# A change to a kernel

A Trainium2 kernel in Tile for eight cores. Each change is traced through the code before it is run; then its result is given, and at the end why.

## The inputs

From the reference program:

~~~python
kernel_name = 'mk_prb_d1_jaxref_r8_148c53'
~~~

The reference program's inputs, by name, type and shape, before any split over the cores:

~~~text
L0_attn_x: bfloat16 [8, 256, 256]
L0_attn_w_qkv: bfloat16 [768, 256]
L0_attn_b_qkv: bfloat16 [768]
L0_attn_w_o: bfloat16 [256, 256]
L0_attn_b_o: bfloat16 [256]
L0_ffn_gate_w: bfloat16 [64, 256]
L0_ffn_w_gate_up: bfloat16 [64, 352, 256]
L0_ffn_w_down: bfloat16 [64, 256, 176]
L0_ffn_ws_gate_up: bfloat16 [704, 256]
L0_ffn_ws_down: bfloat16 [256, 352]
~~~

## The kernel

This version passes the check below.

~~~python
import concourse.bass as bass
from concourse import mybir
BF = mybir.dt.bfloat16
F32 = mybir.dt.float32
ALU = mybir.AluOpType
AF = mybir.ActivationFunctionType
ET = mybir.EngineType
GROUPS = [list(range(8))]
C = 48
NSL = 8 * C
BIG = 3.0e38
def input_shard_spec():
    ax = ("core_a", "core_b", "hbm")
    return {
        "L0_attn_x": (ax, None, None),
        "L0_ffn_w_gate_up": (ax, None, None),
        "L0_ffn_w_down": (ax, None, None),
    }
def kernel(tc, ins, outs):
    from contextlib import ExitStack
    with ExitStack() as st:
        sb = st.enter_context(tc.tile_pool(name="sb", bufs=1))
        wk = st.enter_context(tc.tile_pool(name="wk", bufs=3))
        pt = st.enter_context(tc.tile_pool(name="pt", bufs=2, space=bass.MemoryType.PSUM))
        ps = st.enter_context(tc.tile_pool(name="ps", bufs=5, space=bass.MemoryType.PSUM))
        pa = st.enter_context(tc.tile_pool(name="pa", bufs=1, space=bass.MemoryType.PSUM))
        Kern(tc, ins, outs[0], sb, wk, pt, ps, pa).run()
class Kern:
    def __init__(self, tc, ins, out, sb, wk, pt, ps, pa):
        self.tc, self.nc, self.ins, self.out = tc, tc.nc, ins, out
        self.sb, self.wk, self.pt, self.ps, self.pa = sb, wk, pt, ps, pa
    def f(self):
        return self.ps.tile([128, 512], F32, name="psb", tag="b")
    def b(self):
        return self.pt.tile([128, 1024], BF, name="ptb", tag="t")
    def cp(self, eng, o, i):
        if eng is self.nc.scalar:
            eng.copy(o, i)
        else:
            eng.tensor_copy(o, i)
    def tile(self, shape, dt, name):
        return self.sb.tile(shape, dt, name=name)
    def loads(self):
        nc, ins, tile = self.nc, self.ins, self.tile
        S, A = nc.sync, nc.scalar
        self.x = tile([128, 2, 256], BF, "x")
        S.dma_start(out=self.x[:], in_=ins["L0_attn_x"].rearrange("o (t p) f -> p (o t) f", p=128))
        self.gw = tile([64, 256], BF, "gw")
        A.dma_start(out=self.gw[:], in_=ins["L0_ffn_gate_w"][:, :])
        self.wqkv = tile([128, 6, 256], BF, "wqkv")
        wq = ins["L0_attn_w_qkv"].rearrange("(t p) f -> p t f", p=128)
        S.dma_start(out=self.wqkv[:, 0:4], in_=wq[:, 0:4])
        wgu, wd = ins["L0_ffn_w_gate_up"], ins["L0_ffn_w_down"]
        self.wguA = tile([128, 8, 2, 256], BF, "wguA")
        self.wguB = tile([112, 8, 256], BF, "wguB")
        nc.gpsimd.memset(self.wguB[32:64], 0.0)
        self.wdn = tile([128, 8, 2, 176], BF, "wdn")
        bq = ins["L0_attn_b_qkv"]
        self.bqk16 = tile([128, 4], BF, "bqk16")
        def wpair(ep):
            e2 = slice(2 * ep, 2 * ep + 2)
            for u in range(2):
                S.dma_start(out=self.wguA[:, e2, u], in_=wgu[e2, 176 * u:176 * u + 128, :].rearrange("e p f -> p e f"))
            for u in range(2):
                S.dma_start(out=self.wguB[64 * u:64 * u + 48, e2],
                            in_=wgu[e2, 176 * u + 128:176 * u + 176, :].rearrange("e p f -> p e f"))
            S.dma_start(out=self.wdn[:, e2], in_=wd[e2].rearrange("e (p i) f -> p e i f", i=2))
        S.dma_start(out=self.bqk16[:], in_=bq[0:512].rearrange("(t p) -> p t", p=128))
        S.dma_start(out=self.wqkv[:, 4:6], in_=wq[:, 4:6])
        self.bv = tile([128, 256], BF, "bv")
        S.dma_start(out=self.bv[:], in_=bq[512:768].rearrange("(o f) -> o f", o=1).broadcast_to([128, 256]))
        wpair(0)
        self.wo = tile([128, 2, 256], BF, "wo")
        wpair(1)
        S.dma_start(out=self.wo[:], in_=ins["L0_attn_w_o"].rearrange("(p i) f -> p i f", i=2))
        wpair(2)
        wpair(3)
        self.wsg = tile([128, 6, 256], BF, "wsg")
        wsg = ins["L0_ffn_ws_gate_up"]
        S.dma_start(out=self.wsg[:, 0:5], in_=wsg[0:640].rearrange("(t p) f -> p t f", p=128))
        S.dma_start(out=self.wsg[0:64, 5], in_=wsg[640:704])
        self.wsd = tile([128, 2, 352], BF, "wsd")
        S.dma_start(out=self.wsd[:], in_=ins["L0_ffn_ws_down"].rearrange("(p i) f -> p i f", i=2))
        self.bo = tile([128, 256], BF, "bo")
        S.dma_start(out=self.bo[:], in_=ins["L0_attn_b_o"].rearrange("(o f) -> o f", o=1).broadcast_to([128, 256]))
    def consts(self):
        nc, tile = self.nc, self.tile
        P, V = nc.gpsimd, nc.vector
        self.ones = tile([128, 128], BF, "ones")
        V.memset(self.ones[:], 1.0)
        self.wz = tile([128, 512], BF, "wz")
        V.memset(self.wz[:], 0.0)
        self.ident = tile([128, 128], BF, "ident")
        P.affine_select(out=self.ident[:], in_=self.ones[:], compare_op=ALU.is_equal, fill=0.0, base=0,
                        pattern=[[-1, 128]], channel_multiplier=1)
        self.mhalf = tile([128, 2], F32, "mhalf")
        V.memset(self.mhalf[:], -0.5)
        self.Lx = tile([128, 2, 66], F32, "Lx")
        V.memset(self.Lx[:, :, 64:66], BIG)
        self.tri = tile([128, 128], BF, "tri")
        P.affine_select(out=self.tri[:], in_=self.ones[:], compare_op=ALU.is_gt, fill=0.0, base=0,
                        pattern=[[1, 128]], channel_multiplier=-1)
        self.vaug = tile([128, 2, 16, 17], BF, "vaug")
        V.memset(self.vaug[:, :, :, 16:17], 1.0)
    def consts2(self):
        nc, tile = self.nc, self.tile
        P = nc.gpsimd
        self.iota = tile([128, 2, 32, 8], BF, "iota")
        P.iota(self.iota[:, 0], pattern=[[1, 32], [0, 8]], base=-64, channel_multiplier=0,
               allow_small_or_imprecise_dtypes=True)
        P.iota(self.iota[:, 1], pattern=[[-1, 32], [0, 8]], base=-33, channel_multiplier=0,
               allow_small_or_imprecise_dtypes=True)
        pid = tile([128, 2], mybir.dt.int32, "pid")
        P.iota(pid[:], pattern=[[16, 2]], base=0, channel_multiplier=1)
        pm = tile([128, 2], mybir.dt.int32, "pmi")
        self.nc.vector.tensor_scalar(pm[:], pid[:], 16, None, ALU.bitwise_and)
        self.par = tile([128, 2], F32, "par")
        self.nc.vector.tensor_scalar(self.par[:], pm[:], 1.0 / 16.0, None, ALU.mult)
        self.thr = tile([128, 3, 64], F32, "thr")
        P.memset(self.thr[:, 0:2], 32.0)
        P.memset(self.thr[:, 2], float(C))
    def route_a(self):
        nc, tile = self.nc, self.tile
        V, A, P, T = nc.vector, nc.scalar, nc.gpsimd, nc.tensor
        warm = self.f()
        for _ in range(4):
            T.matmul(warm[:], self.ones[:], self.wz[:], start=True, stop=True)
        p1 = self.b()
        for h in range(2):
            for t in range(2):
                T.transpose(p1[:, h * 256 + t * 128:h * 256 + t * 128 + 128], self.x[:, t, h * 128:h * 128 + 128],
                            self.ident[:])
        xT = tile([128, 2, 256], BF, "xT")
        A.copy(xT[:], p1[:, 0:512].rearrange("p (a b) -> p a b", a=2))
        for h in range(2):
            T.transpose(p1[:, 512 + h * 64:512 + h * 64 + 64], self.gw[:, h * 128:h * 128 + 128], self.ident[0:64, 0:64])
        gwT = tile([128, 2, 64], BF, "gwT")
        V.tensor_copy(gwT[:], p1[:, 512:640].rearrange("p (a b) -> p a b", a=2))
        self.pl = pl = self.f()
        for h in range(2):
            T.matmul(pl[:, 128:192], self.ones[:], gwT[:, h], start=(h == 0), stop=(h == 1))
        for t in range(2):
            for h in range(2):
                T.matmul(pl[:, t * 64:t * 64 + 64], xT[:, h, t * 128:t * 128 + 128], gwT[:, h],
                         start=(h == 0), stop=(h == 1))
        st6 = tile([128, 2, 6], F32, "st6")
        mv = tile([128, 2, 2], F32, "mv")
        for t in range(2):
            V.bn_stats(st6[:, t], self.x[:, t])
        for t in range(2):
            V.bn_aggr(mv[:, t], st6[:, t])
        var2 = tile([128, 2], F32, "var2")
        V.tensor_scalar(var2[:], mv[:, :, 1], 1e-5, None, ALU.add)
        self.rstd = rstd = tile([128, 2], F32, "rstd")
        P.tensor_tensor(rstd[:], var2[:], self.mhalf[:], ALU.pow)
        self.nm = nm = tile([128, 2], F32, "nm")
        V.tensor_scalar(nm[:], mv[:, :, 0], -1.0, None, ALU.mult)
        self.sg = sg = tile([128, 64], F32, "sgs")
        V.tensor_copy(sg[:], pl[:, 128:192])
        self.v8 = v8 = tile([128, 2, 8], F32, "v8")
        for t in range(2):
            V.scalar_tensor_tensor(self.Lx[:, t, 0:64], sg[:], nm[:, t:t + 1], pl[:, t * 64:t * 64 + 64], ALU.mult, ALU.add)
            V.max(v8[:, t], self.Lx[:, t, 0:64])
        self.vm = vm = tile([128, 2], F32, "vm")
        V.tensor_copy(vm[:], v8[:, :, 0])
        V.memset(v8[:, :, 6:8], BIG)
        rep = tile([128, 2, 66], F32, "rep")
        for t in range(2):
            V.match_replace(rep[:, t], v8[:, t], self.Lx[:, t], -BIG)
        self.M = M = tile([128, 2, 64], BF, "M")
        V.tensor_tensor(M[:], rep[:, :, 0:64], self.Lx[:, :, 0:64], ALU.not_equal)
        nmr = tile([128, 2], F32, "nmr")
        V.tensor_tensor(nmr[:], nm[:], rstd[:], ALU.mult)
        self.xn = xn = tile([128, 2, 256], BF, "xn")
        for t in range(2):
            A.activation(xn[:, t], self.x[:, t], AF.Identity, bias=nmr[:, t:t + 1], scale=rstd[:, t:t + 1])
    def route_b(self):
        nc, tile = self.nc, self.tile
        V, A, P, T = nc.vector, nc.scalar, nc.gpsimd, nc.tensor
        M = self.M
        self.pp = pp = self.f()
        T.matmul(pp[:, 0:128], self.tri[:], M[:].rearrange("p t e -> p (t e)"), start=True, stop=True)
        T.matmul(pp[:, 128:256], self.ones[:], M[:].rearrange("p t e -> p (t e)"), start=True, stop=True)
        for t in range(2):
            T.matmul(pp[:, 256:320], self.ones[:], M[:, t], start=(t == 0), stop=(t == 1))
        self.posm = posm = tile([128, 2, 8, 8], BF, "posm")
        for t in range(2):
            V.scalar_tensor_tensor(posm[:, t].rearrange("p j d -> p d j"),
                                   pp[:, t * 64:t * 64 + 64].rearrange("p (d j) -> p d j", d=8),
                                   -64.0, M[:, t].rearrange("p (d j) -> p d j", d=8), ALU.add, ALU.mult)
        self.S = tile([128, 2, 8, 32, 8], BF, "S")
        self.Sw = tile([128, 2, 8, 32, 8], BF, "Sw")
    def onehot(self, jp, eng):
        js = slice(2 * jp, 2 * jp + 2)
        for t in range(2):
            eng.tensor_tensor(self.S[:, t, js], self.posm[:, t, js].unsqueeze(2).broadcast_to([128, 2, 32, 8]),
                              self.iota[:, t].unsqueeze(1).broadcast_to([128, 2, 32, 8]), ALU.is_equal)
    def onehot_w(self, jp, eng):
        js = slice(2 * jp, 2 * jp + 2)
        for t in range(2):
            eng.tensor_tensor(self.Sw[:, t, js], self.S[:, t, js],
                              self.W[:, t, js].unsqueeze(2).broadcast_to([128, 2, 32, 8]), ALU.mult)
    def weights(self):
        nc, tile = self.nc, self.tile
        V, A = nc.vector, nc.scalar
        E = tile([128, 2, 64], F32, "E")
        Z = tile([128, 2], F32, "Z")
        sm = tile([128, 2], F32, "sm")
        nb = tile([128, 2], F32, "nb")
        EM = tile([128, 2, 64], F32, "EM")
        V.scalar_tensor_tensor(nb[:], self.vm[:], -1.0, self.rstd[:], ALU.mult, ALU.mult)
        for t in range(2):
            A.activation(E[:, t], self.Lx[:, t, 0:64], AF.Exp, bias=nb[:, t:t + 1], scale=self.rstd[:, t:t + 1],
                         accum_out=Z[:, t:t + 1])
        over = tile([128, 3, 64], F32, "over")
        V.tensor_tensor(over[:], self.pp[:, 128:320].rearrange("p (a b) -> p a b", a=3), self.thr[:], ALU.is_gt)
        self.ovf = tile([128, 1], F32, "ovf")
        V.reduce_max(self.ovf[:], over[:].rearrange("p a b -> p (a b)"), axis=mybir.AxisListType.X)
        for t in range(2):
            V.scalar_tensor_tensor(EM[:, t], E[:, t], 0.0, self.M[:, t], ALU.add, ALU.mult, accum_out=sm[:, t:t + 1])
        den = tile([128, 2], F32, "den")
        V.scalar_tensor_tensor(den[:], Z[:], 1e-20, sm[:], ALU.mult, ALU.add)
        self.rden = tile([128, 2], F32, "rden")
        V.reciprocal(self.rden[:], den[:])
        self.W = tile([128, 2, 8, 8], BF, "W")
        for t in range(2):
            V.tensor_scalar(self.W[:, t].rearrange("p j d -> p d j"), EM[:, t].rearrange("p (d j) -> p d j", d=8),
                            self.rden[:, t:t + 1], None, ALU.mult)
    def gather(self, jp, cc, engs):
        T = self.nc.tensor
        for jj in range(2):
            j = 2 * jp + jj
            for h in range(2):
                pg = self.f()
                for t in range(2):
                    T.matmul(pg[:, t * 128:t * 128 + 256], self.xn[:, t, h * 128:h * 128 + 128],
                             self.S[:, t, j].rearrange("p c d -> p (c d)"), start=(t == 0), stop=(t == 1),
                             skip_group_check=True)
                self.cp(engs[2 * jj + h], self.xs[:, jp, :, h, jj, :].rearrange("p d c -> p c d"),
                        pg[:, 0:NSL].rearrange("p (c d) -> p c d", c=C))
        inc = cc.remote_dma_broadcast_einops(
            self.xr[:, jp].rearrange("p r h j c -> p r (h j c)"), self.xs[:, jp].rearrange("p d h j c -> p d (h j c)"),
            remote_sem=cc.sems[jp], rearrange="R p S f -> S p R f")
        cc.wait_inc(cc.sems[jp], inc, acquire=[self.xr[:, jp]])
    def qkv_w(self, part):
        T, V = self.nc.tensor, self.nc.vector
        if part == 0:
            self.wqkT = self.tile([128, 2, 512], BF, "wqkT")
            self.wvT = self.tile([128, 2, 256], BF, "wvT")
            p1 = self.b()
            for h in range(2):
                for e in range(4):
                    T.transpose(p1[:, h * 512 + e * 128:h * 512 + e * 128 + 128], self.wqkv[:, e, h * 128:h * 128 + 128],
                                self.ident[:])
            V.tensor_copy(self.wqkT[:].rearrange("p a b -> p (a b)"), p1[:])
        else:
            p1 = self.b()
            for h in range(2):
                for e in range(2):
                    T.transpose(p1[:, h * 256 + e * 128:h * 256 + e * 128 + 128],
                                self.wqkv[:, 4 + e, h * 128:h * 128 + 128], self.ident[:])
            V.tensor_copy(self.wvT[:].rearrange("p a b -> p (a b)"), p1[:, 0:512])
    def xn_t(self):
        T, V = self.nc.tensor, self.nc.vector
        p1 = self.b()
        for h in range(2):
            for t in range(2):
                T.transpose(p1[:, h * 256 + t * 128:h * 256 + t * 128 + 128], self.xn[:, t, h * 128:h * 128 + 128],
                            self.ident[:])
        self.xnT = self.tile([128, 2, 256], BF, "xnT")
        V.tensor_copy(self.xnT[:], p1[:, 0:512].rearrange("p (a b) -> p a b", a=2))
    def qk_prep(self):
        V = self.nc.vector
        self.bqk = self.tile([128, 4], F32, "bqk")
        V.tensor_copy(self.bqk[:], self.bqk16[:])
        self.qT = self.tile([128, 2, 2, 256], BF, "qT")
        self.kT = self.tile([128, 2, 256], BF, "kT")
    def qk(self, g):
        T, V = self.nc.tensor, self.nc.vector
        pq = self.f()
        for w in range(2):
            c0 = w * 256 + g * 128
            for h in range(2):
                T.matmul(pq[:, w * 256:w * 256 + 256], self.wqkT[:, h, c0:c0 + 128], self.xnT[:, h],
                         start=(h == 0), stop=(h == 1))
        V.tensor_scalar(self.kT[:, g], pq[:, 256:512], self.bqk[:, 2 + g:3 + g], None, ALU.add)
        for par in range(2):
            V.tensor_scalar(self.qT[:, par, g], pq[:, 0:256], self.bqk[:, g:g + 1], self.par[:, 1 - par:2 - par],
                            ALU.add, ALU.mult)
    def vproj(self):
        T, V = self.nc.tensor, self.nc.vector
        for t in range(2):
            pv = self.f()
            for h in range(2):
                T.matmul(pv[:, 0:256], self.xnT[:, h, t * 128:t * 128 + 128], self.wvT[:, h], start=(h == 0), stop=(h == 1))
            V.tensor_tensor(self.vaug[:, t, :, 0:16], pv[:, 0:256].rearrange("p (g d) -> p g d", d=16),
                            self.bv[:].rearrange("p (g d) -> p g d", d=16), ALU.add)
    def scores(self, g, par):
        T, A = self.nc.tensor, self.nc.scalar
        if g == 0 and par == 0:
            self.probs = self.tile([128, 16, 2, 256], BF, "probs")
        sps = [self.f() for _ in range(4)]
        for k in range(2):
            for i in range(4):
                r = slice(32 * i, 32 * i + 32)
                T.matmul(sps[i][:, k * 256:k * 256 + 256], self.kT[r, g, k * 128:k * 128 + 128], self.qT[r, par, g, :],
                         start=True, stop=True)
        for i in range(4):
            A.activation(self.probs[:, 8 * g + 2 * i + par].rearrange("p k q -> p (k q)"), sps[i][:], AF.Exp, scale=0.25)
    def pv(self):
        T, V = self.nc.tensor, self.nc.vector
        self.at = at = self.tile([128, 2, 16, 16], BF, "at")
        for q in range(2):
            po = self.f()
            for g in range(16):
                for k in range(2):
                    T.matmul(po[:, g * 17:g * 17 + 17], self.probs[:, g, k, q * 128:q * 128 + 128], self.vaug[:, k, g],
                             start=(k == 0), stop=(k == 1))
            rec = self.wk.tile([128, 16], F32, name="rec")
            pov = po[:, 0:272].rearrange("p (g d) -> p g d", d=17)
            V.reciprocal(rec[:], pov[:, :, 16])
            V.tensor_tensor(at[:, q], pov[:, :, 0:16], rec[:].unsqueeze(2).broadcast_to([128, 16, 16]), ALU.mult)
    def attn_out(self):
        T, V = self.nc.tensor, self.nc.vector
        woT = self.tile([128, 2, 256], BF, "woT")
        p1 = self.b()
        for k in range(2):
            for o in range(2):
                T.transpose(p1[:, k * 256 + o * 128:k * 256 + o * 128 + 128], self.wo[:, o, k * 128:k * 128 + 128], self.ident[:])
        V.tensor_copy(woT[:], p1[:, 0:512].rearrange("p (a b) -> p a b", a=2))
        atT = self.tile([128, 2, 256], BF, "atT")
        p1 = self.b()
        for k in range(2):
            for q in range(2):
                T.transpose(p1[:, k * 256 + q * 128:k * 256 + q * 128 + 128],
                            self.at[:, q].rearrange("p g d -> p (g d)")[:, k * 128:k * 128 + 128], self.ident[:])
        V.tensor_copy(atT[:], p1[:, 0:512].rearrange("p (a b) -> p a b", a=2))
        self.acc = acc = self.pa.tile([128, 2, 2, 128], F32, name="acc")
        for t in range(2):
            T.matmul(acc[:, t], self.ident[:], self.x[:, t].rearrange("p (q i) -> p i q", i=2),
                     start=(t == 0), stop=False, skip_group_check=True)
        for t in range(2):
            for k in range(2):
                T.matmul(acc[:, t].rearrange("p a b -> p (a b)"), atT[:, k, t * 128:t * 128 + 128], woT[:, k],
                         start=False, stop=False, skip_group_check=True)
    def exp_w(self, e, ea, eb):
        T = self.nc.tensor
        p1 = self.b()
        for h in range(2):
            for u in range(2):
                T.transpose(p1[:, h * 384 + u * 128:h * 384 + u * 128 + 128], self.wguA[:, e, u, h * 128:h * 128 + 128],
                            self.ident[:])
            T.transpose(p1[:, h * 384 + 256:h * 384 + 368], self.wguB[:, e, h * 128:h * 128 + 128], self.ident[0:112, 0:112])
        self.cp(ea, self.wguT[:, e, :, 0:368], p1[:, 0:768].rearrange("p (a b) -> p a b", a=2)[:, :, 0:368])
        p1 = self.b()
        for i in range(2):
            T.transpose(p1[:, i * 128:i * 128 + 128], self.wdn[:, e, i, 0:128], self.ident[:])
            T.transpose(p1[0:48, 256 + i * 128:256 + i * 128 + 128], self.wdn[:, e, i, 128:176], self.ident[:])
        self.cp(eb, self.wdT[:, e, 0], p1[:, 0:256])
        self.cp(eb, self.wdT[0:48, e, 1], p1[0:48, 256:512])
    def shared_w(self):
        T, V = self.nc.tensor, self.nc.vector
        self.wsgT = self.tile([128, 2, 704], BF, "wsgT")
        for h in range(2):
            p1 = self.b()
            for e in range(6):
                n = 128 if e < 5 else 64
                T.transpose(p1[:, e * 128:e * 128 + n], self.wsg[0:n, e, h * 128:h * 128 + 128], self.ident[0:n, 0:n])
            V.tensor_copy(self.wsgT[:, h], p1[:, 0:704])
        self.wsdT = self.tile([128, 3, 256], BF, "wsdT")
        p1 = self.b()
        for m in range(3):
            n = 128 if m < 2 else 96
            for i in range(2):
                T.transpose(p1[0:n, m * 256 + i * 128:m * 256 + i * 128 + 128], self.wsd[:, i, m * 128:m * 128 + n], self.ident[:])
        V.tensor_copy(self.wsdT[:, 0:2], p1[:, 0:512].rearrange("p (a b) -> p a b", a=2))
        V.tensor_copy(self.wsdT[0:96, 2], p1[0:96, 512:768])
    def shared(self):
        T, V, A = self.nc.tensor, self.nc.vector, self.nc.scalar
        acts = self.tile([128, 3, 256], BF, "acts")
        for m in range(3):
            n = 128 if m < 2 else 96
            pm = self.f()
            for u in range(2):
                for h in range(2):
                    c0 = u * 352 + m * 128
                    T.matmul(pm[0:n, u * 256:u * 256 + 256], self.wsgT[:, h, c0:c0 + n], self.xnT[:, h],
                             start=(h == 0), stop=(h == 1))
            sil = self.wk.tile([128, NSL], BF, name="sil")
            A.activation(sil[0:n, 0:256], pm[0:n, 0:256], AF.Silu)
            V.tensor_tensor(acts[0:n, m], sil[0:n, 0:256], pm[0:n, 256:512], ALU.mult)
        for t in range(2):
            for m in range(3):
                n = 128 if m < 2 else 96
                T.matmul(self.acc[:, t].rearrange("p a b -> p (a b)"), acts[0:n, m, t * 128:t * 128 + 128], self.wsdT[0:n, m],
                         start=False, stop=False, skip_group_check=True)
    def comb_t(self, j):
        T, V = self.nc.tensor, self.nc.vector
        p1 = self.b()
        for t in range(2):
            for k in range(2):
                T.transpose(p1[:, (t * 2 + k) * 128:(t * 2 + k) * 128 + 128],
                            self.Sw[:, t, j].rearrange("p c d -> p (c d)")[:, k * 128:k * 128 + 128], self.ident[:])
        V.tensor_copy(self.G[:, j].rearrange("p t k m -> p (t k m)"), p1[:, 0:512])
    def scatter(self, j):
        T = self.nc.tensor
        for t in range(2):
            for k in range(2):
                T.matmul(self.acc[:, t].rearrange("p a b -> p (a b)"), self.G[:, j, t, k], self.yr[:, j, t + k],
                         start=False, stop=(j == 7 and k == 1), skip_group_check=True)
    def expert(self, j, cc):
        T, V, A = self.nc.tensor, self.nc.vector, self.nc.scalar
        jp, jj = j // 2, j % 2
        pgs = [self.f() for _ in range(3)]
        for m in (0, 2, 1):
            n = 128 if m < 2 else 112
            for h in range(2):
                T.matmul(pgs[m][0:n, 0:NSL], self.wguT[:, j, h, m * 128:m * 128 + n], self.xr[:, jp, :, h, jj, :],
                         start=(h == 0), stop=(h == 1))
        wk = self.wk
        s0 = wk.tile([128, NSL], BF, name="sil")
        s1 = wk.tile([128, NSL], BF, name="sil1")
        a0 = wk.tile([128, C, 8], BF, name="a0")
        a1 = wk.tile([128, C, 8], BF, name="a1")
        A.activation(s0[:], pgs[0][:, 0:NSL], AF.Silu)
        A.activation(s1[0:48], pgs[2][0:48, 0:NSL], AF.Silu)
        V.tensor_tensor(a1[0:48], s1[0:48].rearrange("p (r c) -> p c r", r=8),
                        pgs[2][64:112, 0:NSL].rearrange("p (r c) -> p c r", r=8), ALU.mult)
        V.tensor_tensor(a0[:], s0[:].rearrange("p (r c) -> p c r", r=8),
                        pgs[1][:, 0:NSL].rearrange("p (r c) -> p c r", r=8), ALU.mult)
        return a0, a1
    def down(self, j, a, cc):
        T, V, A = self.nc.tensor, self.nc.vector, self.nc.scalar
        a0f = a[0][:].rearrange("p c r -> p (c r)")
        a1f = a[1][:].rearrange("p c r -> p (c r)")
        for k0, n, eng in ((0, 2, A), (2, 1, V)):
            py = self.f()
            for k in range(k0, k0 + n):
                o = py[:, (k - k0) * 256:(k - k0) * 256 + 256]
                T.matmul(o, a0f[:, k * 128:k * 128 + 128], self.wdT[:, j, 0], start=True, stop=False)
                T.matmul(o, a1f[0:48, k * 128:k * 128 + 128], self.wdT[0:48, j, 1], start=False, stop=True)
            self.cp(eng, self.ys[:, j, k0:k0 + n].rearrange("p a b -> p (a b)"), py[:, 0:n * 256])
        inc = cc.remote_dma_broadcast_einops(
            self.yr[:, j].rearrange("p k h -> p (k h)"), self.ys[:, j].rearrange("p k h -> p (k h)"),
            remote_sem=cc.sems[4 + j], rearrange="R (c S) f -> S (c R) f", sizes={"c": 16})
        cc.wait_inc(cc.sems[4 + j], inc, acquire=[self.yr[:, j]])
    def run(self):
        tc, nc, tile = self.tc, self.nc, self.tile
        V, A, P = nc.vector, nc.scalar, nc.gpsimd
        self.loads()
        self.consts()
        self.xs = tile([128, 4, 8, 2, 2, C], BF, "xs")
        self.xr = tile([128, 4, 8, 2, 2, C], BF, "xr")
        self.ys = tile([128, 8, 3, 256], BF, "ys")
        self.yr = tile([128, 8, 3, 256], BF, "yr")
        fin = [tile([128, 256], BF, "fin%d" % t) for t in range(2)]
        every = [tile([128, 8, 256], BF, "every%d" % t) for t in range(2)]
        self.wguT = tile([128, 8, 2, 384], BF, "wguT")
        self.wdT = tile([128, 8, 2, 256], BF, "wdT")
        self.G = tile([128, 8, 2, 2, 128], BF, "G")
        with tc.collective(replica_groups=GROUPS, sems=14,
                           shared_outs=[self.xr[:], self.yr[:], every[0][:], every[1][:]]) as cc:
            with tc.manual_schedule(engines={ET.PE}):
                self.consts2()
                self.route_a()
                self.qkv_w(0)
                self.xn_t()
                self.qk_prep()
                self.qk(0)
                self.qk(1)
                self.route_b()
                self.onehot(0, V)
                self.scores(0, 0)
                self.exp_w(0, V, V)
                self.gather(0, cc, (V, V, V, V))
                self.onehot(1, V)
                self.scores(0, 1)
                self.qkv_w(1)
                self.vproj()
                self.weights()
                self.gather(1, cc, (V, V, V, V))
                self.exp_w(1, V, V)
                self.onehot(2, V)
                self.scores(1, 0)
                self.exp_w(2, V, V)
                self.onehot(3, V)
                self.scores(1, 1)
                self.gather(2, cc, (V, A, V, A))
                self.exp_w(3, V, V)
                self.gather(3, cc, (V, A, V, A))
                self.pv()
                self.shared_w()
                self.attn_out()
                self.shared()
                for jp in range(4):
                    self.onehot_w(jp, P)
                pend = None
                for j in range(8):
                    if j + 4 < 8:
                        self.exp_w(j + 4, V, A)
                    a = self.expert(j, cc)
                    if pend is not None:
                        self.down(pend[0], pend[1], cc)
                    pend = (j, a)
                    self.comb_t(j)
                    if j >= 3:
                        self.scatter(j - 3)
                self.down(7, pend[1], cc)
                for j in (5, 6, 7):
                    self.scatter(j)
            o = self.out.rearrange("b (t p) f -> t p b f", p=128)
            for t in range(2):
                V.tensor_tensor(fin[t][:].rearrange("p (q i) -> p i q", i=2), self.acc[:, t],
                                self.bo[:].rearrange("p (q i) -> p i q", i=2), ALU.add)
                inc = cc.remote_dma_broadcast_einops(every[t][:], fin[t][:], remote_sem=cc.sems[12 + t],
                                                     repeat="R p f -> S p R f")
                cc.wait_inc(cc.sems[12 + t], inc, acquire=[every[t][:]])
                nc.sync.dma_start(out=o[t], in_=every[t][:])
~~~

## The check

Each version is built for the chip and then run in the instruction-level simulator with its race detector on. The run must end, and the outputs must be finite and agree with the reference within bounds. A version can fail by a data race, a semaphore race, a deadlock, NaN or inf, wrong values, a read of memory that it has not written, or a refusal by the build. The simulator fills memory that was never written with NaN and refuses most reads of bytes that still belong to an earlier tile. Tile gives a tile its slot at its first write; tiles of one tag take their slots in the order in which the code first writes them, while other ready work may be reordered; a deadlock over slots is found when the kernel is built.

## Change 1, to the kernel above

~~~diff
--- before.py
+++ after.py
@@ -13,8 +13,6 @@
     ax = ("core_a", "core_b", "hbm")
     return {
         "L0_attn_x": (ax, None, None),
-        "L0_ffn_w_gate_up": (ax, None, None),
-        "L0_ffn_w_down": (ax, None, None),
     }
 def kernel(tc, ins, outs):
     from contextlib import ExitStack
@@ -49,40 +47,41 @@
         A.dma_start(out=self.gw[:], in_=ins["L0_ffn_gate_w"][:, :])
         self.wqkv = tile([128, 6, 256], BF, "wqkv")
         wq = ins["L0_attn_w_qkv"].rearrange("(t p) f -> p t f", p=128)
-        S.dma_start(out=self.wqkv[:, 0:4], in_=wq[:, 0:4])
-        wgu, wd = ins["L0_ffn_w_gate_up"], ins["L0_ffn_w_down"]
-        self.wguA = tile([128, 8, 2, 256], BF, "wguA")
-        self.wguB = tile([112, 8, 256], BF, "wguB")
-        nc.gpsimd.memset(self.wguB[32:64], 0.0)
-        self.wdn = tile([128, 8, 2, 176], BF, "wdn")
+        S.dma_start(out=self.wqkv[:], in_=wq)
         bq = ins["L0_attn_b_qkv"]
         self.bqk16 = tile([128, 4], BF, "bqk16")
-        def wpair(ep):
-            e2 = slice(2 * ep, 2 * ep + 2)
-            for u in range(2):
-                S.dma_start(out=self.wguA[:, e2, u], in_=wgu[e2, 176 * u:176 * u + 128, :].rearrange("e p f -> p e f"))
-            for u in range(2):
-                S.dma_start(out=self.wguB[64 * u:64 * u + 48, e2],
-                            in_=wgu[e2, 176 * u + 128:176 * u + 176, :].rearrange("e p f -> p e f"))
-            S.dma_start(out=self.wdn[:, e2], in_=wd[e2].rearrange("e (p i) f -> p e i f", i=2))
-        S.dma_start(out=self.bqk16[:], in_=bq[0:512].rearrange("(t p) -> p t", p=128))
-        S.dma_start(out=self.wqkv[:, 4:6], in_=wq[:, 4:6])
-        self.bv = tile([128, 256], BF, "bv")
-        S.dma_start(out=self.bv[:], in_=bq[512:768].rearrange("(o f) -> o f", o=1).broadcast_to([128, 256]))
-        wpair(0)
-        self.wo = tile([128, 2, 256], BF, "wo")
-        wpair(1)
-        S.dma_start(out=self.wo[:], in_=ins["L0_attn_w_o"].rearrange("(p i) f -> p i f", i=2))
-        wpair(2)
-        wpair(3)
+        A.dma_start(out=self.bqk16[:], in_=bq[0:512].rearrange("(t p) -> p t", p=128))
+        self.wgu = ins["L0_ffn_w_gate_up"].rearrange("e (u r) f -> r e u f", u=2)
+        self.wd = ins["L0_ffn_w_down"].rearrange("e (p i) f -> p e i f", i=2)
+        self.wguA = tile([112, 8, 2, 256], BF, "wguA")
+        self.wguB = tile([128, 8, 256], BF, "wguB")
+        self.wdn = tile([128, 8, 2, 176], BF, "wdn")
+        base = S.partition_id() * 8
+        for ep in range(4):
+            self.load_pair(base, ep)
+            if ep == 0:
+                self.bv = tile([128, 256], BF, "bv")
+                S.dma_start(out=self.bv[:], in_=bq[512:768].rearrange("(o f) -> o f", o=1).broadcast_to([128, 256]))
+            if ep == 1:
+                self.wo = tile([128, 2, 256], BF, "wo")
+                S.dma_start(out=self.wo[:], in_=ins["L0_attn_w_o"].rearrange("(p i) f -> p i f", i=2))
         self.wsg = tile([128, 6, 256], BF, "wsg")
         wsg = ins["L0_ffn_ws_gate_up"]
         S.dma_start(out=self.wsg[:, 0:5], in_=wsg[0:640].rearrange("(t p) f -> p t f", p=128))
-        S.dma_start(out=self.wsg[0:64, 5], in_=wsg[640:704])
+        S.dma_start(out=self.wsg[:, 5], in_=wsg[576:704])
         self.wsd = tile([128, 2, 352], BF, "wsd")
         S.dma_start(out=self.wsd[:], in_=ins["L0_ffn_ws_down"].rearrange("(p i) f -> p i f", i=2))
         self.bo = tile([128, 256], BF, "bo")
         S.dma_start(out=self.bo[:], in_=ins["L0_attn_b_o"].rearrange("(o f) -> o f", o=1).broadcast_to([128, 256]))
+    def load_pair(self, base, ep):
+        S = self.nc.sync
+        e2 = slice(2 * ep, 2 * ep + 2)
+        src = bass.ds(base + 2 * ep, 2)
+        for u in range(2):
+            S.dma_start(out=self.wguA[:, e2, u], in_=self.wgu[0:112, src, u])
+        for u in range(2):
+            S.dma_start(out=self.wguB[64 * u:64 * u + 64, e2], in_=self.wgu[112:176, src, u])
+        S.dma_start(out=self.wdn[:, e2], in_=self.wd[:, src])
     def consts(self):
         nc, tile = self.nc, self.tile
         P, V = nc.gpsimd, nc.vector
@@ -105,6 +104,9 @@
     def consts2(self):
         nc, tile = self.nc, self.tile
         P = nc.gpsimd
+        self.a1 = [tile([128, C, 8], BF, "a1_%d" % i) for i in range(3)]
+        for a1 in self.a1:
+            P.memset(a1[0:64], 0.0)
         self.iota = tile([128, 2, 32, 8], BF, "iota")
         P.iota(self.iota[:, 0], pattern=[[1, 32], [0, 8]], base=-64, channel_multiplier=0,
                allow_small_or_imprecise_dtypes=True)
@@ -222,10 +224,15 @@
         V.scalar_tensor_tensor(den[:], Z[:], 1e-20, sm[:], ALU.mult, ALU.add)
         self.rden = tile([128, 2], F32, "rden")
         V.reciprocal(self.rden[:], den[:])
+        ok = tile([128, 1], F32, "ok")
+        V.tensor_scalar(ok[:], self.ovf[:], -1.0, 1.0, ALU.mult, ALU.add)
+        rok = tile([128, 2], F32, "rok")
+        V.tensor_scalar(rok[:], self.rden[:], ok[:, 0:1], None, ALU.mult)
+        self.EM = EM
         self.W = tile([128, 2, 8, 8], BF, "W")
         for t in range(2):
             V.tensor_scalar(self.W[:, t].rearrange("p j d -> p d j"), EM[:, t].rearrange("p (d j) -> p d j", d=8),
-                            self.rden[:, t:t + 1], None, ALU.mult)
+                            rok[:, t:t + 1], None, ALU.mult)
     def gather(self, jp, cc, engs):
         T = self.nc.tensor
         for jj in range(2):
@@ -268,25 +275,28 @@
                 T.transpose(p1[:, h * 256 + t * 128:h * 256 + t * 128 + 128], self.xn[:, t, h * 128:h * 128 + 128],
                             self.ident[:])
         self.xnT = self.tile([128, 2, 256], BF, "xnT")
-        V.tensor_copy(self.xnT[:], p1[:, 0:512].rearrange("p (a b) -> p a b", a=2))
+        self.nc.scalar.copy(self.xnT[:], p1[:, 0:512].rearrange("p (a b) -> p a b", a=2))
     def qk_prep(self):
         V = self.nc.vector
         self.bqk = self.tile([128, 4], F32, "bqk")
         V.tensor_copy(self.bqk[:], self.bqk16[:])
+        self.bqm = self.tile([128, 2, 2], F32, "bqm")
+        for par in range(2):
+            V.tensor_scalar(self.bqm[:, par], self.bqk[:, 0:2], self.par[:, 1 - par:2 - par], None, ALU.mult)
         self.qT = self.tile([128, 2, 2, 256], BF, "qT")
         self.kT = self.tile([128, 2, 256], BF, "kT")
     def qk(self, g):
-        T, V = self.nc.tensor, self.nc.vector
+        T, A = self.nc.tensor, self.nc.scalar
         pq = self.f()
         for w in range(2):
             c0 = w * 256 + g * 128
             for h in range(2):
                 T.matmul(pq[:, w * 256:w * 256 + 256], self.wqkT[:, h, c0:c0 + 128], self.xnT[:, h],
                          start=(h == 0), stop=(h == 1))
-        V.tensor_scalar(self.kT[:, g], pq[:, 256:512], self.bqk[:, 2 + g:3 + g], None, ALU.add)
+        A.activation(self.kT[:, g], pq[:, 256:512], AF.Identity, bias=self.bqk[:, 2 + g:3 + g])
         for par in range(2):
-            V.tensor_scalar(self.qT[:, par, g], pq[:, 0:256], self.bqk[:, g:g + 1], self.par[:, 1 - par:2 - par],
-                            ALU.add, ALU.mult)
+            A.activation(self.qT[:, par, g], pq[:, 0:256], AF.Identity, bias=self.bqm[:, par, g:g + 1],
+                         scale=self.par[:, 1 - par:2 - par])
     def vproj(self):
         T, V = self.nc.tensor, self.nc.vector
         for t in range(2):
@@ -310,6 +320,7 @@
     def pv(self):
         T, V = self.nc.tensor, self.nc.vector
         self.at = at = self.tile([128, 2, 16, 16], BF, "at")
+        self.bad = self.tile([128, 3], F32, "bad")
         for q in range(2):
             po = self.f()
             for g in range(16):
@@ -320,6 +331,85 @@
             pov = po[:, 0:272].rearrange("p (g d) -> p g d", d=17)
             V.reciprocal(rec[:], pov[:, :, 16])
             V.tensor_tensor(at[:, q], pov[:, :, 0:16], rec[:].unsqueeze(2).broadcast_to([128, 16, 16]), ALU.mult)
+            lo = self.wk.tile([128, 16], F32, name="lo")
+            V.tensor_scalar(lo[:], pov[:, :, 16], 1e-30, None, ALU.is_lt)
+            V.scalar_tensor_tensor(lo[:], pov[:, :, 16], 1e30, lo[:], ALU.is_gt, ALU.add, accum_out=self.bad[:, q:q + 1])
+    def flag(self):
+        nc, V, T = self.nc, self.nc.vector, self.nc.tensor
+        V.tensor_copy(self.bad[:, 2:3], self.ovf[:])
+        fb = self.tile([128, 1], BF, "flagb")
+        fs = self.tile([128, 1], F32, "flags")
+        V.reduce_sum(fs[:], self.bad[:], axis=mybir.AxisListType.X)
+        V.tensor_scalar(fb[:], fs[:], 1.0, None, ALU.min)
+        pf = self.f()
+        T.matmul(pf[:, 0:1], self.ones[:], fb[:], start=True, stop=True)
+        fi = self.tile([128, 1], mybir.dt.int32, "flagi")
+        V.tensor_scalar(fi[:], pf[:, 0:1], 1.0, None, ALU.min)
+        self.reg = nc.values_load(fi[0:1, 0:1], min_val=0, max_val=1)
+    def fallback(self):
+        tc, nc = self.tc, self.nc
+        T, V, A, S = nc.tensor, nc.vector, nc.scalar, nc.sync
+        wk, tile = self.wk, self.tile
+        for hd in range(16):
+            g, i, par = hd // 8, (hd % 8) // 2, hd % 2
+            r = slice(32 * i, 32 * i + 32)
+            for q in range(2):
+                ss = self.f()
+                T.matmul(ss[:, 0:256], self.qT[r, par, g, q * 128:q * 128 + 128], self.kT[r, g, :], start=True, stop=True)
+                mx = wk.tile([128, 1], F32, name="fmx")
+                V.reduce_max(mx[:], ss[:, 0:256], axis=mybir.AxisListType.X)
+                V.tensor_scalar(mx[:], mx[:], -0.25, None, ALU.mult)
+                pr = wk.tile([128, 256], BF, name="fpr")
+                A.activation(pr[:], ss[:, 0:256], AF.Exp, scale=0.25, bias=mx[:, 0:1])
+                pp = self.b()
+                for k in range(2):
+                    T.transpose(pp[:, k * 128:k * 128 + 128], pr[:, k * 128:k * 128 + 128], self.ident[:])
+                pT = wk.tile([128, 256], BF, name="fpT")
+                V.tensor_copy(pT[:], pp[:, 0:256])
+                po = self.f()
+                for k in range(2):
+                    T.matmul(po[:, 0:17], pT[:, k * 128:k * 128 + 128], self.vaug[:, k, hd], start=(k == 0), stop=(k == 1))
+                rc = wk.tile([128, 1], F32, name="frc")
+                V.reciprocal(rc[:], po[:, 16:17])
+                V.tensor_scalar(self.at[:, q, hd], po[:, 0:16], rc[:, 0:1], None, ALU.mult)
+        Wd = tile([128, 2, 64], F32, "Wd")
+        rd = tile([128, 2], F32, "rd")
+        V.tensor_scalar(rd[:], self.rden[:], self.ovf[:, 0:1], None, ALU.mult)
+        for t in range(2):
+            V.tensor_scalar(Wd[:, t], self.EM[:, t], rd[:, t:t + 1], None, ALU.mult)
+        with tc.For_i(0, 64) as e:
+            wA = wk.tile([112, 2, 256], BF, name="fwA")
+            wB = wk.tile([128, 256], BF, name="fwB")
+            wD = wk.tile([128, 2, 176], BF, name="fwD")
+            for u in range(2):
+                S.dma_start(out=wA[:, u], in_=self.wgu[0:112, bass.ds(e, 1), u])
+                S.dma_start(out=wB[64 * u:64 * u + 64], in_=self.wgu[112:176, bass.ds(e, 1), u])
+            S.dma_start(out=wD[:], in_=self.wd[:, bass.ds(e, 1)])
+            gT = wk.tile([128, 2, 352], BF, name="fgT")
+            dT = wk.tile([128, 2, 256], BF, name="fdT")
+            self.w_trans(wA[:], wB[:], wD[:], gT[:].rearrange("p a b -> p (a b)"), dT[:].rearrange("p a b -> p (a b)"), V, V)
+            wc = wk.tile([128, 2, 1], F32, name="fwc")
+            V.tensor_copy(wc[:], Wd[:, :, bass.ds(e, 1)])
+            pgs = [self.f() for _ in range(3)]
+            for m in range(3):
+                c0, n = 112 * m, 112 if m < 2 else 128
+                for h in range(2):
+                    T.matmul(pgs[m][0:n, 0:256], gT[:, h, c0:c0 + n], self.xnT[:, h], start=(h == 0), stop=(h == 1))
+            s0 = wk.tile([128, 256], BF, name="fs0")
+            s1 = wk.tile([128, 256], BF, name="fs1")
+            a0 = wk.tile([128, 256], BF, name="fa0")
+            a1 = wk.tile([128, 256], BF, name="fa1")
+            A.activation(s0[0:112], pgs[0][0:112, 0:256], AF.Silu)
+            A.activation(s1[64:128], pgs[2][0:64, 0:256], AF.Silu)
+            V.memset(a1[0:64], 0.0)
+            V.tensor_tensor(a0[0:112], s0[0:112], pgs[1][0:112, 0:256], ALU.mult)
+            V.tensor_tensor(a1[64:128], s1[64:128], pgs[2][64:128, 0:256], ALU.mult)
+            for t in range(2):
+                py = self.f()
+                T.matmul(py[:, 0:256], a0[0:112, t * 128:t * 128 + 128], dT[0:112, 0], start=True, stop=False)
+                T.matmul(py[:, 0:256], a1[:, t * 128:t * 128 + 128], dT[:, 1], start=False, stop=True)
+                ex = self.extra[:, t].rearrange("p a b -> p (a b)")
+                V.scalar_tensor_tensor(ex, py[:, 0:256], wc[:, t, 0:1], ex, ALU.mult, ALU.add)
     def attn_out(self):
         T, V = self.nc.tensor, self.nc.vector
         woT = self.tile([128, 2, 256], BF, "woT")
@@ -343,29 +433,31 @@
             for k in range(2):
                 T.matmul(acc[:, t].rearrange("p a b -> p (a b)"), atT[:, k, t * 128:t * 128 + 128], woT[:, k],
                          start=False, stop=False, skip_group_check=True)
-    def exp_w(self, e, ea, eb):
+    def w_trans(self, wA, wB, wD, oG, oD, ea, eb):
         T = self.nc.tensor
         p1 = self.b()
         for h in range(2):
             for u in range(2):
-                T.transpose(p1[:, h * 384 + u * 128:h * 384 + u * 128 + 128], self.wguA[:, e, u, h * 128:h * 128 + 128],
-                            self.ident[:])
-            T.transpose(p1[:, h * 384 + 256:h * 384 + 368], self.wguB[:, e, h * 128:h * 128 + 128], self.ident[0:112, 0:112])
-        self.cp(ea, self.wguT[:, e, :, 0:368], p1[:, 0:768].rearrange("p (a b) -> p a b", a=2)[:, :, 0:368])
-        p1 = self.b()
-        for i in range(2):
-            T.transpose(p1[:, i * 128:i * 128 + 128], self.wdn[:, e, i, 0:128], self.ident[:])
-            T.transpose(p1[0:48, 256 + i * 128:256 + i * 128 + 128], self.wdn[:, e, i, 128:176], self.ident[:])
-        self.cp(eb, self.wdT[:, e, 0], p1[:, 0:256])
-        self.cp(eb, self.wdT[0:48, e, 1], p1[0:48, 256:512])
+                T.transpose(p1[:, h * 352 + u * 112:h * 352 + u * 112 + 112], wA[:, u, h * 128:h * 128 + 128],
+                            self.ident[0:112, 0:112])
+            T.transpose(p1[:, h * 352 + 224:h * 352 + 352], wB[:, h * 128:h * 128 + 128], self.ident[:])
+        self.cp(ea, oG, p1[:, 0:704])
+        p1 = self.b()
+        for k in range(2):
+            for i in range(2):
+                T.transpose(p1[:, k * 256 + i * 128:k * 256 + i * 128 + 128], wD[:, i, 48 * k:48 * k + 128], self.ident[:])
+        self.cp(eb, oD, p1[:, 0:512])
+    def exp_w(self, e, ea, eb):
+        self.w_trans(self.wguA[:, e], self.wguB[:, e], self.wdn[:, e], self.wguT[:, e].rearrange("p a b -> p (a b)"),
+                     self.wdT[:, e].rearrange("p a b -> p (a b)"), ea, eb)
     def shared_w(self):
         T, V = self.nc.tensor, self.nc.vector
         self.wsgT = self.tile([128, 2, 704], BF, "wsgT")
         for h in range(2):
             p1 = self.b()
             for e in range(6):
-                n = 128 if e < 5 else 64
-                T.transpose(p1[:, e * 128:e * 128 + n], self.wsg[0:n, e, h * 128:h * 128 + 128], self.ident[0:n, 0:n])
+                c0 = 128 * e if e < 5 else 576
+                T.transpose(p1[:, c0:c0 + 128], self.wsg[:, e, h * 128:h * 128 + 128], self.ident[:])
             V.tensor_copy(self.wsgT[:, h], p1[:, 0:704])
         self.wsdT = self.tile([128, 3, 256], BF, "wsdT")
         p1 = self.b()
@@ -413,21 +505,21 @@
         jp, jj = j // 2, j % 2
         pgs = [self.f() for _ in range(3)]
         for m in (0, 2, 1):
-            n = 128 if m < 2 else 112
+            c0, n = 112 * m, 112 if m < 2 else 128
             for h in range(2):
-                T.matmul(pgs[m][0:n, 0:NSL], self.wguT[:, j, h, m * 128:m * 128 + n], self.xr[:, jp, :, h, jj, :],
+                T.matmul(pgs[m][0:n, 0:NSL], self.wguT[:, j, h, c0:c0 + n], self.xr[:, jp, :, h, jj, :],
                          start=(h == 0), stop=(h == 1))
         wk = self.wk
         s0 = wk.tile([128, NSL], BF, name="sil")
         s1 = wk.tile([128, NSL], BF, name="sil1")
         a0 = wk.tile([128, C, 8], BF, name="a0")
-        a1 = wk.tile([128, C, 8], BF, name="a1")
-        A.activation(s0[:], pgs[0][:, 0:NSL], AF.Silu)
-        A.activation(s1[0:48], pgs[2][0:48, 0:NSL], AF.Silu)
-        V.tensor_tensor(a1[0:48], s1[0:48].rearrange("p (r c) -> p c r", r=8),
-                        pgs[2][64:112, 0:NSL].rearrange("p (r c) -> p c r", r=8), ALU.mult)
-        V.tensor_tensor(a0[:], s0[:].rearrange("p (r c) -> p c r", r=8),
-                        pgs[1][:, 0:NSL].rearrange("p (r c) -> p c r", r=8), ALU.mult)
+        a1 = self.a1[j % 3]
+        A.activation(s0[0:112], pgs[0][0:112, 0:NSL], AF.Silu)
+        A.activation(s1[64:128], pgs[2][0:64, 0:NSL], AF.Silu)
+        V.tensor_tensor(a0[0:112], s0[0:112].rearrange("p (r c) -> p c r", r=8),
+                        pgs[1][0:112, 0:NSL].rearrange("p (r c) -> p c r", r=8), ALU.mult)
+        V.tensor_tensor(a1[64:128], s1[64:128].rearrange("p (r c) -> p c r", r=8),
+                        pgs[2][64:128, 0:NSL].rearrange("p (r c) -> p c r", r=8), ALU.mult)
         return a0, a1
     def down(self, j, a, cc):
         T, V, A = self.nc.tensor, self.nc.vector, self.nc.scalar
@@ -437,8 +529,8 @@
             py = self.f()
             for k in range(k0, k0 + n):
                 o = py[:, (k - k0) * 256:(k - k0) * 256 + 256]
-                T.matmul(o, a0f[:, k * 128:k * 128 + 128], self.wdT[:, j, 0], start=True, stop=False)
-                T.matmul(o, a1f[0:48, k * 128:k * 128 + 128], self.wdT[0:48, j, 1], start=False, stop=True)
+                T.matmul(o, a0f[0:112, k * 128:k * 128 + 128], self.wdT[0:112, j, 0], start=True, stop=False)
+                T.matmul(o, a1f[:, k * 128:k * 128 + 128], self.wdT[:, j, 1], start=False, stop=True)
             self.cp(eng, self.ys[:, j, k0:k0 + n].rearrange("p a b -> p (a b)"), py[:, 0:n * 256])
         inc = cc.remote_dma_broadcast_einops(
             self.yr[:, j].rearrange("p k h -> p (k h)"), self.ys[:, j].rearrange("p k h -> p (k h)"),
@@ -455,64 +547,89 @@
         self.yr = tile([128, 8, 3, 256], BF, "yr")
         fin = [tile([128, 256], BF, "fin%d" % t) for t in range(2)]
         every = [tile([128, 8, 256], BF, "every%d" % t) for t in range(2)]
-        self.wguT = tile([128, 8, 2, 384], BF, "wguT")
+        self.wguT = tile([128, 8, 2, 352], BF, "wguT")
         self.wdT = tile([128, 8, 2, 256], BF, "wdT")
         self.G = tile([128, 8, 2, 2, 128], BF, "G")
         with tc.collective(replica_groups=GROUPS, sems=14,
                            shared_outs=[self.xr[:], self.yr[:], every[0][:], every[1][:]]) as cc:
             with tc.manual_schedule(engines={ET.PE}):
-                self.consts2()
                 self.route_a()
                 self.qkv_w(0)
                 self.xn_t()
+                self.consts2()
                 self.qk_prep()
-                self.qk(0)
-                self.qk(1)
                 self.route_b()
                 self.onehot(0, V)
+                self.qk(0)
+                self.exp_w(0, V, V)
+                self.qk(1)
+                self.gather(0, cc, (V, A, V, A))
                 self.scores(0, 0)
-                self.exp_w(0, V, V)
-                self.gather(0, cc, (V, V, V, V))
                 self.onehot(1, V)
                 self.scores(0, 1)
+                self.gather(1, cc, (V, V, V, V))
+                self.exp_w(1, V, V)
+                self.weights()
+                self.scores(1, 0)
                 self.qkv_w(1)
                 self.vproj()
-                self.weights()
-                self.gather(1, cc, (V, V, V, V))
-                self.exp_w(1, V, V)
+                self.scores(1, 1)
+                self.onehot_w(0, P)
+                self.onehot_w(1, P)
                 self.onehot(2, V)
-                self.scores(1, 0)
+                self.gather(2, cc, (V, V, V, V))
                 self.exp_w(2, V, V)
+                a0 = self.expert(0, cc)
                 self.onehot(3, V)
-                self.scores(1, 1)
-                self.gather(2, cc, (V, A, V, A))
+                self.onehot_w(2, P)
+                self.onehot_w(3, P)
+                self.pv()
+                self.gather(3, cc, (V, A, V, A))
+                self.flag()
+                self.down(0, a0, cc)
+                self.comb_t(0)
                 self.exp_w(3, V, V)
-                self.gather(3, cc, (V, A, V, A))
-                self.pv()
+                a1 = self.expert(1, cc)
                 self.shared_w()
+                self.down(1, a1, cc)
+                self.comb_t(1)
+                self.exp_w(4, V, A)
+                self.init_extra()
+            with tc.If(self.reg > 0):
+                self.fallback()
+            with tc.manual_schedule(engines={ET.PE}):
+                a2 = self.expert(2, cc)
                 self.attn_out()
+                self.scatter(0)
+                self.down(2, a2, cc)
+                self.comb_t(2)
+                self.exp_w(5, V, A)
+                a3 = self.expert(3, cc)
                 self.shared()
-                for jp in range(4):
-                    self.onehot_w(jp, P)
-                pend = None
-                for j in range(8):
-                    if j + 4 < 8:
-                        self.exp_w(j + 4, V, A)
-                    a = self.expert(j, cc)
-                    if pend is not None:
-                        self.down(pend[0], pend[1], cc)
-                    pend = (j, a)
+                self.down(3, a3, cc)
+                self.scatter(1)
+                self.exp_w(6, V, A)
+                a = self.expert(4, cc)
+                self.comb_t(3)
+                self.comb_t(4)
+                self.exp_w(7, V, A)
+                for j in (5, 6, 7):
+                    a_ = self.expert(j, cc)
+                    self.down(j - 1, a, cc)
+                    a = a_
                     self.comb_t(j)
-                    if j >= 3:
-                        self.scatter(j - 3)
-                self.down(7, pend[1], cc)
+                    self.scatter(j - 3)
+                self.down(7, a, cc)
                 for j in (5, 6, 7):
                     self.scatter(j)
             o = self.out.rearrange("b (t p) f -> t p b f", p=128)
             for t in range(2):
-                V.tensor_tensor(fin[t][:].rearrange("p (q i) -> p i q", i=2), self.acc[:, t],
-                                self.bo[:].rearrange("p (q i) -> p i q", i=2), ALU.add)
+                V.tensor_tensor(fin[t][:].rearrange("p (q i) -> p i q", i=2), self.acc[:, t], self.extra[:, t], ALU.add)
                 inc = cc.remote_dma_broadcast_einops(every[t][:], fin[t][:], remote_sem=cc.sems[12 + t],
                                                      repeat="R p f -> S p R f")
                 cc.wait_inc(cc.sems[12 + t], inc, acquire=[every[t][:]])
                 nc.sync.dma_start(out=o[t], in_=every[t][:])
+    def init_extra(self):
+        self.extra = self.tile([128, 2, 2, 128], F32, "extra")
+        for t in range(2):
+            self.nc.gpsimd.tensor_copy(self.extra[:, t], self.bo[:].rearrange("p (q i) -> p i q", i=2))
~~~

### Trace

1. Hunks in order.
 - The shard spec drops both expert weights.
 - Loads: `wguA` becomes [112,8,2,256], `wguB` becomes [128,8,256], with expert slices at `S.partition_id() * 8`. `wqkv` is one DMA, `bqk16` moves to the ACT queue, and `wsg[:, 5]` takes rows 576:704.
 - `consts2` adds three persistent `a1_*` tiles with rows 0:64 zeroed.
 - `weights` scales by `rok`. `xn_t` and `qk` evacuate on ScalarE, and `bqm` is new.
 - `pv` adds `lo` and `bad`. `flag`, `fallback` (new `f*` tags in `wk`) and `init_extra` are new.
 - `w_trans` replaces the body of `exp_w`, and `wguT` rows become 352 wide. `shared_w`, `expert` and `down` get new indices.
 - `run` is reordered, with a `tc.If` between two manual sections. The output adds `extra` instead of `bo`.

2. Expert selection. With full tensors, core 0 reads experts 0..7 and core 7 has base 56. At ep=3 the slice is 62..63, the last pair of 64. The source `wgu[0:112, src, u]` is [112,2,256], and so is the destination. `wguB` rows 0:64 hold gate rows 112:176, and rows 64:128 hold up rows 112:176. All 128 rows are written, so removing the memset of rows 32:64 leaves no hole. The routing columns `(d j)` also give core d the experts 8d..8d+7, which closes the match.

3. `w_trans`. For h=0, u=0 writes columns 0:112, u=1 writes 112:224, and wB writes 224:352. For h=1 they are 352:464, 464:576 and 576:704. The copy reads 0:704, all written, and 1408 bytes fit one 2 KiB bank. The PSUM page of the Trainium skill says a 2-byte transpose writes two slots per 4-byte word. Starts 112, 224, 352 and 464 are all even and so are the lengths, so every pair is an aligned word.

4. Down weights. k=0 takes hidden columns 0:128 and k=1 takes 48:176, so row p of k=1 is hidden 48+p and rows 64:128 are hidden 112:176. `down` uses rows 0:112 of k=0 and all 128 rows of k=1. Does k=1 count hidden 48:112 twice? Rows 0:64 of `a1` are zero by `P.memset(a1[0:64], 0.0)`, and `expert` writes only `a1[64:128]`. The weights there are finite, so the product is zero.

5. `expert`. m=0 uses columns 0:112 (gate), m=1 uses 112:224 (up), and m=2 uses 224:352 (gate tail, up tail). `s1[64:128]` is written from `pgs[2][0:64]`. The product reads `s1[64:128]` with `pgs[2][64:128]`, one PSUM input. Rows 112:128 of `a0` are unwritten, but `down` stops at 112. Experts 0, 3 and 6 share `a1_0`; `down(0)` is issued before `expert(3)` and `down(3)` before `expert(6)`, so Tile's dependencies order the reuse.

6. `shared_w`. e=4 writes columns 512:640 from rows 512:640, and e=5 writes 576:704 from rows 576:704. Columns 576:640 are written twice with the same values, and transposes overwrite rather than add. Both are TensorE writes in issue order.

7. Moved names. `par` comes from `consts2`, now before `qk_prep`; `iota` precedes `onehot(0)` and `thr` precedes `weights`. In `qk`, x·par + b·par equals the old (x+b)·par. `W` precedes the first `onehot_w`, and every `Sw` pair precedes its `comb_t`. `EM`, `rden` and `ovf` come from `weights`, before `flag`.

8. PSUM slots. `pt` 2, `ps` 5 and `pa` 1 make 8 banks. `pp` stays live from `route_b` until `over` in `weights`, now later. `scores(0, 0)` needs four tiles at once, and five minus `pp` leaves four. `gather(1)` needs one tile at a time. From `expert(4)` on, three gate tiles are taken before `down` takes its own two. No cycle is formed.

9. Cross-core order. `expert(0)` waits on `xr[0]`, which needs only every core's `gather(0)`, issued earlier. `scatter(0)` follows `down(0)`. In the loop, j=5 does `down(4)` and `scatter(2)`, and j=7 does `down(6)` and `scatter(4)`. The tail does `down(7)`, then scatters 5, 6 and 7. Each semaphore 0..13 is still used once per core.

10. `acc`. The `start=(t == 0)` matmul is in `attn_out`, and the first other writer is `scatter(0)`, directly after it. `shared` and all later scatters accumulate. `fin` is `acc` plus `extra`, and `extra` holds `bo` in the same `p i q` order, so the bias enters once.

11. Is the flag zero? `ovf` is 0 where counts stay within thresholds. The earlier version gave right values without any fallback, so its inputs did not overflow. Exp sums between 1e-30 and 1e30 give `bad`=0. All three columns of `bad` are written before the sum. The branch should not run, and `ok` = 1 leaves W unchanged.

12. The fallback must still build. `ss`, `po` and `py` each take one bank. Inputs `kT`, `qT`, `vaug` and `xnT` are written earlier. One doubt is `wA[:, u]`, which is [112,256] against a source of [112,1,256]; `wD[:]` likewise lacks a unit dimension. Element counts and order agree, and no printed line shows whether the builder insists on equal rank. That stays open.

13. Space, in bytes per partition. Loads are 29064; consts 3416; consts2 4120; route_a 3512; route_b 16640; weights 2104; q/k/v tiles 7200; probs 16384. `at` through `rd` take 1566; attention output 2048; shared 5888; xs/xr/ys/yr 49152; fin and every 9216; wguT, wdT and G 27648; extra 2048. That gives 180006. `wk` is 10192 per set: `sil`, `sil1`, `a0`, `rec` and `lo` take 2432, and the `f*` tags 7760. Three sets are 30576, for a total of 210582. Rounding small tiles to 32 bytes adds about 900, giving about 211490. The SBUF page of the Trainium skill gives about 208 KiB usable, so it fits with about 1.3 KiB left.

14. The `If` between sections. The flag matmul and its VectorE chain depend only on earlier work, so `values_load` can complete. No PSUM tile written before the branch is read after it. The branch waits on no collective semaphore. How the builder treats a `For_i` inside an `If` within a collective is not shown.

15. Weighing. No certain fault was found. The riskiest new access is the full 128-row read of `a1`, closed by the memset of rows 0:64 together with the write of 64:128. Residual risk lies in the build: the unit-dimension DMAs, the thin space margin and the nested control flow. The forecast is a pass.

Verdict before the run: it passes the check (chance of passing: 66 in 100).

### Result

The version passed the check.

## Why change 1 passed

A near version read memory that it had not written, or went out of bounds:

~~~text
concourse.bass_interp.WorkerFailure: Worker process crashed during simulation: 1 (exit code 1), 2 (exit code 1), 7 (exit code 1)
Worker 1 raised RuntimeError: Attempt to read data for sbuf tensor S_290 (id: 66) accessed memory that's uninitialized
(The other workers' errors are in this exception's `raised`, and on stderr.)
~~~

From that version to this one:

~~~diff
--- before.py
+++ after.py
@@ -575,6 +575,6 @@
                 self.vproj()
                 self.scores(1, 1)
-                for jp in range(4):
-                    self.onehot_w(jp, P)
+                self.onehot_w(0, P)
+                self.onehot_w(1, P)
                 self.onehot(2, V)
                 self.gather(2, cc, (V, V, V, V))
@@ -582,4 +582,6 @@
                 a0 = self.expert(0, cc)
                 self.onehot(3, V)
+                self.onehot_w(2, P)
+                self.onehot_w(3, P)
                 self.pv()
                 self.gather(3, cc, (V, A, V, A))
~~~

The easiest place to break was the moved `onehot_w`. It multiplies `self.S[:, t, js]` by `W`, and columns `2 * jp` to `2 * jp + 1` of `S` have only one writer, `onehot(jp, V)`. In the passing order `self.onehot_w(0, P)` and `self.onehot_w(1, P)` follow `onehot(0, V)`, `onehot(1, V)` and `weights()`. `self.onehot_w(2, P)` and `self.onehot_w(3, P)` come only after `onehot(2, V)` and `self.onehot(3, V)`.

The near version ran `for jp in range(4)` before `onehot(2, V)`. The trips jp=2 and jp=3 then read `S` columns 4 to 7, for which no earlier line is a writer. The message names tensor `S_290`, which matches the tile created as "S", and says "accessed memory that's uninitialized". It does not name the instruction; the jp=2 read is the likely first.

The deciding rule comes from the check as stated and from the message: most reads of a tile must follow a write of the same bytes of that tile. Tile tracks dependencies from the order in which the code writes accesses, so a later `onehot` cannot serve an earlier read; it becomes a write that must follow it. In the kernel before the change, the same four-trip loop stood after `onehot(3, V)` and all gathers. On a chip, the near order would multiply leftover SBUF bytes (not run).

The trace in hindsight. The forecast was right. One sentence of step 14 is too broad, "The branch waits on no collective semaphore": the branch's own code reads no acquired buffer, but `expert(0)` stands before `flag()` and `expert(1)` before the branch in the same manual TensorE order, and their matmuls read `xr[:, 0]`, which waits for the count on `cc.sems[0]`. That is harmless, since every core issues `gather(0)` before it. The space sums recount to the same 180006, 10192 and 210582 bytes, and the semaphore and slot walks agree with the code.

The gap is in step 7: it checked that `W` precedes the first `onehot_w` and that each `Sw` pair precedes its `comb_t`, but not that each `S` pair precedes its `onehot_w`, the spot the near version broke. Step 15 named `a1` instead.

Step 11 inferred from the earlier pass that the branch stays untaken, which is a guess about the inputs. The pass settles the doubts of steps 12, 13 and 14 about the build: unit-dimension DMAs, space and the loop inside the branch. It does not show the fallback's values.

To carry over. When a loop over pieces of a tile is moved ahead in a reordered schedule, check for each piece that the call writing it stands before the call reading it, for every input and not only the newest one.
